# A change to a kernel

A Trainium2 kernel in raw Bass. Each change is traced through the code before it is run; then its result is given, and at the end why.

## The inputs

From the reference program:

~~~python
kernel_name = 'mk_flamingo_gated_d4_seqx_r8_059d29'
~~~

The reference program's inputs, by name, type and shape:

~~~text
x: float32 [16, 128, 128]
ctx_1024: float32 [16, 128, 128]
mask_BxS2_bk0: bool [16, 128]
mask_BxSxS2_ik1: int32 [16, 128, 128]
g_xattn: float32 [4]
g_ffn: float32 [4]
L0_xattn_wq: float32 [128, 128]
L0_xattn_wk: float32 [128, 128]
L0_xattn_wv: float32 [128, 128]
L0_xattn_wo: float32 [128, 128]
L0_ffn_router_w: float32 [8, 128]
L0_ffn_router_b: float32 [8]
L0_ffn_expert_w: float32 [8, 128, 128]
L0_ffn_expert_b: float32 [8, 128]
L1_xattn_Wq: float32 [1024, 128]
L1_xattn_Wk: float32 [1024, 128]
L1_xattn_Wv: float32 [1024, 128]
L1_xattn_Wu: float32 [128, 1024]
L1_xattn_bu: float32 [128]
L1_xattn_qn_w: float32 [64]
L1_xattn_qn_b: float32 [64]
L1_xattn_kn_w: float32 [64]
L1_xattn_kn_b: float32 [64]
L1_ffn_Wr: float32 [128, 8]
L1_ffn_br: float32 [8]
L1_ffn_W_up: float32 [4, 128, 341]
L1_ffn_b_up: float32 [4, 341]
L1_ffn_W_down: float32 [8, 341, 128]
L1_ffn_b_down: float32 [8, 128]
L2_xattn_Wq: float32 [128, 1024]
L2_xattn_Wkv: float32 [128, 2048]
L2_xattn_Wout: float32 [1024, 128]
L2_xattn_b_out: float32 [128]
L2_ffn_gate_w1: float32 [128, 128]
L2_ffn_gate_b1: float32 [128]
L2_ffn_gate_w2: float32 [8, 128]
L2_ffn_gate_b2: float32 [8]
L2_ffn_W1: float32 [512, 128]
L2_ffn_b1: float32 [512]
L2_ffn_W2: float32 [128, 512]
L2_ffn_b2: float32 [128]
L2_ffn_TW1: float32 [8, 512, 128]
L2_ffn_Tb1: float32 [8, 512]
L2_ffn_TW2: float32 [8, 128, 512]
L2_ffn_Tb2: float32 [8, 128]
L3_xattn_gamma: float32 [128]
L3_xattn_beta: float32 [128]
L3_ffn_Wq: float32 [128, 128]
L3_ffn_Wk: float32 [128, 128]
L3_ffn_Wv: float32 [128, 128]
L3_ffn_Wo: float32 [128, 128]
L3_ffn_bo: float32 [128]
L3_ffn_Wr: float32 [128, 8]
L3_ffn_We1: float32 [8, 128, 512]
L3_ffn_be1: float32 [8, 512]
L3_ffn_We2: float32 [8, 512, 128]
L3_ffn_be2: float32 [8, 128]
L3_ffn_ln1_g: float32 [128]
L3_ffn_ln1_b: float32 [128]
L3_ffn_ln2_g: float32 [128]
L3_ffn_ln2_b: float32 [128]
~~~

## The kernel

This version passes the check below. Parts that the changes do not touch are left out, as marked.

~~~python
from contextlib import ExitStack
import numpy as np
import concourse.bass as bass
from concourse import mybir
F32 = mybir.dt.float32
I32 = mybir.dt.int32
U32 = mybir.dt.uint32
U8 = mybir.dt.uint8
BF16 = mybir.dt.bfloat16
ALU = mybir.AluOpType
ACT = mybir.ActivationFunctionType
AX = mybir.AxisListType
B, S, D = 16, 128, 128
H = 16
# ... lines 15 to 19 left out
def await_count(engine, semaphore, count):
    engine.wait_ge(semaphore, count)
    if not isinstance(count, int):
        engine.nop(nofuse=True)
class Item:
    def __init__(self, turn, offset, unroll, total):
        self.turn, self.offset, self.unroll = turn, offset, unroll
        self.number = turn * unroll + offset
        self.alive = not isinstance(turn, int) or 0 <= self.number < total
# ... lines 29 to 39 left out
    def part(self, parts):
        return self.turn * (self.unroll // parts) + self.offset // parts, self.offset % parts
    def older_than(self, k):
        return not isinstance(self.turn, int) or self.number >= k
def sweep(engine, total, unroll, depth, body, rolled=True):
    head = min(-(-(depth + max(2, unroll)) // unroll) * unroll, total) if rolled else total
    def step(turn, phase):
        body(lambda lag: Item(turn, phase - lag, unroll, total))
    for n in range(head):
        step(n // unroll, n % unroll)
    if total > head:
        with engine.Fori(head // unroll, total // unroll) as turn:
            for phase in range(unroll):
                step(turn, phase)
    for n in range(total, total + depth):
        step(n // unroll, n % unroll)
# ... lines 56 to 141 left out
def stage_correlation(nc, k):
    with ExitStack() as ctx:
        sem = lambda what: nc.alloc_semaphore(f"cor_{what}")
        sb = lambda what, shape, dt=F32: ctx.enter_context(nc.sbuf_tensor(f"cor_{what}", shape, dt))
# ... lines 146 to 153 left out
        inverted, corr_kept = sem("inverted"), sem("corr_kept")
        maxed, indexed, gathered = sem("maxed"), sem("indexed"), sem("gathered")
        with nc.Block(no_gpsimd_drain=True) as block:
# ... lines 157 to 162 left out
            def _(pool):
                pool.wait_ge(k.loaded["ctx"], 16)
                def body(at):
# ... lines 166 to 173 left out
            def _(pe):
                pe.wait_ge(k.loaded["dft"], 16)
                pe.wait_ge(k.loaded["w0"], 16)
                def body(at):
# ... lines 178 to 199 left out
                    if b.alive:
# ... lines 201 to 207 left out
                        last.then_inc(inverted, 1)
                sweep(pe, B, 2, 2, body)
            @block.scalar
            def _(act):
                def body(at):
# ... lines 213 to 227 left out
                    if b.alive:
                        n, p = b.number, b.slot(2)
                        await_count(act, inverted, n + 1)
# ... lines 231 to 235 left out
            def _(dve):
                def body(at):
                    b = at(0)
                    if b.alive:
                        n, p = b.number, b.slot(2)
                        await_count(dve, keys_kept, n + 1)
                        if b.older_than(2):
                            await_count(dve, inverted, n - 1)
# ... lines 244 to 262 left out
        rows = sb("rows", [128, B * 8])
# ... lines 264 to 297 left out
        y_done, updated, summed = sem("y_done"), sem("updated"), sem("summed")
        v_bank, mix_bank, g_bank, y_bank = k.ps[0:2], k.ps[2:4], k.ps[4:6], k.ps[6:8]
        QUADS = B // 4
        with nc.Block(no_gpsimd_drain=True) as block:
            @block.tensor
            def _(pe):
# ... lines 304 to 319 left out
                for q in range(QUADS):
# ... lines 321 to 336 left out
                    last.then_inc(y_done, 1)
            @block.scalar
            def _(act):
                def keep_products(q):
# ... lines 341 to 346 left out
                    if q >= 2:
                        act.wait_ge(y_done, q - 1)
                    act.activation(g[:, p, :], g_bank[p][:, :], ACT.Copy).then_inc(g_kept, 1)
                keep_products(0)
                for q in range(QUADS):
                    p = q % 2
                    act.wait_ge(mix_turned, q + 1)
                    if q >= 2:
                        act.wait_ge(y_done, q - 1)
# ... lines 356 to 361 left out
            def _(dve):
                def mixing(q):
                    if q >= 2:
                        dve.wait_ge(mix_turned, q - 1)
                    dve.tensor_tensor(mix[:, q % 2, :].rearrange("p (b h c) -> p b h c", b=4, c=8),
                                      k.hmask.unsqueeze(1).unsqueeze(3).to_broadcast([128, 4, H, 8]),
                                      rows[:, q * 32:(q + 1) * 32].rearrange("p (b c) -> p b c", c=8)
                                      .unsqueeze(2).to_broadcast([128, 4, H, 8]), ALU.mult).then_inc(mixed, 1)
                mixing(0)
                mixing(1)
                for q in range(QUADS):
# ... lines 373 to 375 left out
                    dve.wait_ge(y_done, q + 1)
# ... lines 377 to 414 left out
def router_softmax(nc, k, name):
    with ExitStack() as ctx:
        top = ctx.enter_context(nc.sbuf_tensor(f"{name}_top", [128, B], F32))
        chain, shifted, exped = (nc.alloc_semaphore(f"{name}_{what}")
# ... lines 419 to 422 left out
        def _(dve):
# ... lines 424 to 429 left out
            dve.reciprocal(top[:, :], top[:, :]).then_inc(chain, 1)
# ... lines 431 to 436 left out
def gate_biases(nc, k, name):
    with ExitStack() as ctx:
        turned, kept, done = (nc.alloc_semaphore(f"{name}_gates_{what}") for what in ("turned", "kept", "done"))
# ... lines 440 to 491 left out
def add_experts_0(nc, k, moments):
    with ExitStack() as ctx:
# ... lines 494 to 499 left out
        means, meaned = ctx.enter_context(nc.sbuf_tensor("e0_means", [128, 2 * H], F32)), sem("meaned")
# ... lines 501 to 503 left out
        def _(pool):
            def body(at):
# ... lines 506 to 513 left out
        def _(pe):
            pe.wait_ge(k.loaded["w1"], 16)
            def body(at):
# ... lines 517 to 530 left out
        def _(dve):
            def body(at):
# ... lines 533 to 559 left out
def stage_head_attention(nc, k, name, wq, wk, wv, wo, bias_row, gate, qk_norm=None, key_mask=None):
    W = 64
    G = B * 4
# ... lines 563 to 569 left out
    with ExitStack() as ctx:
        sem = lambda what: nc.alloc_semaphore(f"{name}_{what}")
        sb = lambda what, shape, dt=F32: ctx.enter_context(nc.sbuf_tensor(f"{name}_{what}", shape, dt))
        xs, cs, cv = sb("xs", [128, 2, D]), sb("cs", [128, 2, D]), sb("cv", [128, 2, D])
        qT, kT = sb("qT", [128, 2, 8 * 128]), sb("kT", [128, 2, 8 * 128])
        va, oT = sb("va", [128, 2, H, W + 1]), sb("oT", [128, 2, 8 * 128])
        shifted, probs, pT = sb("shifted", [128, 2, 512]), sb("probs", [128, 2, 512]), sb("pT", [128, 2, 512])
        mx, rec, on = sb("mx", [128, 2, 4]), sb("rec", [128, 2, 4]), sb("on", [128, 2, 4, 2, W])
# ... lines 578 to 583 left out
        scored, maxed, subtracted, exped = sem("scored"), sem("maxed"), sem("subtracted"), sem("exped")
        p_turned, p_kept = sem("p_turned"), sem("p_kept")
        v_projected, v_kept, weighted = sem("v_projected"), sem("v_kept"), sem("weighted")
        inverted, o_normed, o_turned, o_kept = sem("inverted"), sem("o_normed"), sem("o_turned"), sem("o_kept")
        y_done = sem("y_done")
        norm = Norm(nc, ctx, name, k)
        score_bank, value_bank, qkt_bank, out_bank = [k.ps[0], k.ps[1]], k.ps[4], k.ps[6], k.ps[7]
        project_bank, turn_bank = ([k.ps[2], k.ps[3]], [k.ps[5]]) if qk_norm is not None else ([k.ps[5]], [k.ps[2], k.ps[3]])
# ... lines 592 to 594 left out
        def _(pool):
            pool.memset(va[:, :, :, W:W + 1], 1.0).then_inc(cleared, 1)
            def body(at):
# ... lines 598 to 608 left out
        def _(pe):
# ... lines 610 to 621 left out
            def values(i):
# ... lines 623 to 625 left out
                if i.older_than(1):
                    await_count(pe, o_normed, m)
# ... lines 628 to 631 left out
                last.then_inc(weighted, 1)
# ... lines 633 to 643 left out
            def turn_o(i, at):
                await_count(pe, o_normed, i.number + 2 - i.offset % 2)
# ... lines 646 to 651 left out
            def scores(i):
                m, (b, g), p = i.number, i.part(4), (i.offset // 4) % 2
                await_count(pe, qk_kept, 4 * b + (3 if g < 2 else 4))
                if i.older_than(2):
                    await_count(pe, subtracted, m)
# ... lines 657 to 662 left out
                for j in range(4):
                    at_pair = (2 * g + j) * 128
                    for a in range(2):
                        last = pe.matmul(score_bank[a][:, j * 128:(j + 1) * 128], qT[halves[a], p, at_pair:at_pair + 128],
                                         kT[halves[a], p, at_pair:at_pair + 128],
                                         start=key_mask is None, stop=key_mask is None or j == 3)
                        if j == 3:
                            last.then_inc(scored, 1)
            def output(i, at):
# ... lines 672 to 675 left out
                pe.matmul(y, k.ones[0:1, :], bias_row, start=True, stop=False)
                for j in range(8):
                    last = pe.matmul(y, oT[:, p, j * 128:(j + 1) * 128], wo[:, j * 128:(j + 1) * 128],
                                     start=False, stop=j == 7)
                last.then_inc(y_done, 1)
            def project_v(i, at):
                m, (b, g), p = i.number, i.part(4), (i.offset // 4) % 2
# ... lines 683 to 699 left out
            def project_qk(i):
                m, (b, g), p = i.number, i.part(4), (i.offset // 4) % 2
# ... lines 702 to 704 left out
                bank = project_bank[i.slot(projects)]
# ... lines 706 to 717 left out
            def body(at):
# ... lines 719 to 730 left out
                if at(lag["turn_x"]).ends_batch:
                    await_out_bank(at, ("turn_o", "out"))
                    norm.transpose(pe, batch_of(at(lag["turn_x"])), out_bank[:, 384:512])
# ... lines 734 to 737 left out
            sweep(pe, G, 8, depth, body, rolled=False)
        @block.scalar
        def _(act):
            act.preload_act_table_set(LOG_EXP)
            def square(i):
# ... lines 743 to 745 left out
                act.activation(sq[:, :], project_bank[i.slot(projects)][:, :], ACT.Square).then_inc(squared, 1)
            def keep_o(i):
                m, (b, g), p = i.number, i.part(4), (i.offset // 4) % 2
                await_count(act, o_turned, m + 1)
                if g == 0 and i.older_than(8):
                    await_count(act, y_done, b - 1)
                act.activation(oT[:, p, g * 256:(g + 1) * 256], out_bank[:, 0:256],
                               ACT.Copy).then_inc(o_kept, 1)
            def log_variance(i):
                v = ssq[:, i.slot(2), :]
                await_count(act, ssq_ready, i.number + 1)
                act.activation(v, v, ACT.Ln, bias=k.eps5[:, 0:1], scale=1.0 / W).then_inc(qk_logged, 1)
            def keep_qk(i):
                m, (b, g), p = i.number, i.part(4), (i.offset // 4) % 2
                await_count(act, qk_turned if qk_norm is not None else qk_projected, m + 1)
                bank = qkt_bank if qk_norm is not None else project_bank[i.slot(projects)]
                if g == 0 and i.older_than(8):
                    await_count(act, scored, 4 * b - 4)
                target = (qT if g < 2 else kT)[:, p, (g % 2) * 512:(g % 2) * 512 + 512]
# ... lines 765 to 775 left out
            def keep_p(i):
                m, p = i.number, i.slot(2)
                await_count(act, p_turned, m + 1)
                if i.older_than(2):
                    await_count(act, weighted, m - 1)
                act.activation(pT[:, p, :], turn_bank[i.slot(turns)][:, :], ACT.Copy).then_inc(p_kept, 1)
            def keep_v(i):
                m, (b, g), p = i.number, i.part(4), (i.offset // 4) % 2
                await_count(act, v_projected, m + 1)
                if g == 0 and i.older_than(8):
                    await_count(act, weighted, 4 * b - 4)
                if isinstance(m, int) and m < 4:
                    act.wait_ge(cleared, 1)
                act.activation(va[:, p, 4 * g:4 * g + 4, 0:W],
                               qkt_bank[:, 0:256].rearrange("p (h w) -> p h w", h=4),
                               ACT.Copy).then_inc(v_kept, 1)
            def exponentials(i):
                m, p = i.number, i.slot(2)
                await_count(act, subtracted, m + 1)
                if i.older_than(2):
                    await_count(act, p_turned, m - 1)
                act.activation(probs[:, p, :], shifted[:, p, :], ACT.Exp, scale=W ** -0.5).then_inc(exped, 1)
            def body(at):
                if at(lag["normalise"]).ends_batch:
                    norm.rstd(act, batch_of(at(lag["normalise"])))
# ... lines 801 to 816 left out
            sweep(act, G, 8, depth, body, rolled=False)
        @block.vector
        def _(dve):
            def head_sums(i):
# ... lines 821 to 823 left out
                dve.tensor_reduce(ssq[:, i.slot(2), :], sq[:, :].rearrange("p (h w) -> p h w", w=W), AX.X,
                                  ALU.add).then_inc(ssq_ready, 1)
            o = value_bank[:, 0:4 * (W + 1)].rearrange("p (h w) -> p h w", h=4)
            def invert_sums(i):
                m, p = i.number, i.slot(2)
                await_count(dve, weighted, m + 1)
                dve.reciprocal(rec[:, p, :], o[:, :, W:W + 1].rearrange("p h w -> p (h w)")).then_inc(inverted, 1)
            def normalise_o(i):
                m, p = i.number, i.slot(2)
                await_count(dve, inverted, m + 1)
                if i.older_than(4):
                    await_count(dve, o_turned, m - 2 - i.offset % 2)
                dve.tensor_tensor(on[:, i.offset // 2 % 2, :, i.offset % 2, :], o[:, :, 0:W],
                                  rec[:, p, :].unsqueeze(2).to_broadcast([128, 4, W]),
                                  ALU.mult).then_inc(o_normed, 1)
            def normalise_qk(i):
# ... lines 840 to 843 left out
                dve.tensor_tensor(qn[:, p, :].rearrange("p (h w) -> p h w", w=W),
                                  project_bank[i.slot(projects)][:, :].rearrange("p (h w) -> p h w", w=W),
                                  ssq[:, p, :].unsqueeze(2).to_broadcast([128, 8, W]),
                                  ALU.mult).then_inc(qk_normed, 1)
            def maxima(i):
                await_count(dve, scored, i.number + 1)
                dve.tensor_reduce(mx[:, i.slot(2), :], score_bank[i.slot(2)][:, :].rearrange("p (h s) -> p h s", h=4),
                                  AX.X, ALU.max).then_inc(maxed, 1)
            def subtract(i):
# ... lines 853 to 856 left out
                dve.tensor_tensor(shifted[:, p, :].rearrange("p (h s) -> p h s", h=4),
                                  score_bank[p][:, :].rearrange("p (h s) -> p h s", h=4),
                                  mx[:, p, :].unsqueeze(2).to_broadcast([128, 4, S]),
                                  ALU.subtract).then_inc(subtracted, 1)
            def body(at):
# ... lines 862 to 865 left out
                if at(lag["normalise"]).ends_batch:
                    norm.normalise(dve, batch_of(at(lag["normalise"])))
# ... lines 868 to 873 left out
                if at(lag["out"]).ends_batch:
                    b = batch_of(at(lag["out"]))
                    await_count(dve, y_done, b.number + 1)
                    norm.update(dve, b, out_bank[:, 256:384], k.tg[:, gate:gate + 1])
                if at(lag["turn_x"]).ends_batch:
                    norm.keep(dve, batch_of(at(lag["turn_x"])), out_bank[:, 384:512])
                if at(lag["values"]).alive:
                    normalise_o(at(lag["values"]))
            sweep(dve, G, 8, depth, body, rolled=False)
def batch_of(item):
    return Item(item.turn, item.offset // 4, item.unroll // 4, B)
def centre_projections(act, k, halves, means, meaned):
    W, HEADS = 64, 2 * H
    head = lambda tensor, h: tensor[:, h * W:(h + 1) * W]
    act.wait_ge(k.loaded["a1"], 16)
    for h in range(HEADS):
        act.activation(head(halves, h), head(k.a1, h), ACT.Identity, scale=-1.0 / W,
# ... lines 891 to 897 left out
def stage_attention_2(nc, k):
    with ExitStack() as ctx:
        mask_row = ctx.enter_context(nc.sbuf_tensor("mask_row", [128, B * S], BF16))
# ... lines 901 to 913 left out
def choose_tokens(nc, k, early):
    CAP = B * S // E
# ... lines 916 to 918 left out
    with ExitStack() as ctx:
        sem = lambda what: nc.alloc_semaphore(f"choice_{what}")
        sb = lambda what, shape, dt=F32: ctx.enter_context(nc.sbuf_tensor(f"choice_{what}", shape, dt))
        floor, cand = sb("floor", [128, E], I32), sb("cand", [128, TRIED + 1, E], I32)
        above = sb("above", [128, B, TRIED, E], BF16)
        ones_bf = sb("ones", [128, 128], BF16)
# ... lines 925 to 931 left out
        with nc.Block(no_gpsimd_drain=True) as block:
# ... lines 933 to 991 left out
            def _(pe):
# ... lines 993 to 1008 left out
                pe.matmul(k.ps[1][:, 0:128], k.ones, flat(over), start=True, stop=True)
                pe.matmul(k.ps[2][:, 0:128], k.ones, flat(same), start=True, stop=True)
# ... lines 1011 to 1018 left out
def expert_quads(nc, k, name, groups, blocks, per_group, up, up_bias, down, function, finish_of, wait_for,
                 early=None):
    READY = 0 if early is None else early.shape[1]
    width = per_group * D
# ... lines 1023 to 1025 left out
    ADDS = 4 * per_group
    with ExitStack() as ctx:
        sem = lambda what: nc.alloc_semaphore(f"{name}_{what}")
        hidden = ctx.enter_context(nc.sbuf_tensor(f"{name}_hidden", [128, 2, NB, 512], F32))
        up_done, hidden_ready, down_done, added = (sem("up_done"), sem("hidden_ready"), sem("down_done"),
                                                   sem("added"))
# ... lines 1032 to 1035 left out
        def is_ready(item):
            return isinstance(item.number, int) and item.number < READY
# ... lines 1038 to 1045 left out
        def _(pe):
            for w in wait_for:
                pe.wait_ge(k.loaded[w], 16)
            def body(at):
                i = at(0)
                if i.alive and not is_ready(i):
                    m, (q, g) = i.number, i.part(groups)
                    for f, rows in enumerate(blocks):
                        n = (m - READY) * NB + f
                        if not isinstance(n, int) or n >= UPS:
                            await_count(pe, hidden_ready, n - UPS + 1)
                        bank = up_bank_of(i, f)
                        pe.matmul(bank[0:rows, :], up(g, f), col(k.XNT, q, 512), start=True,
                                  stop=True).then_inc(up_done, 1)
                i = at(1)
                if i.alive:
                    m, (q, g), p = i.number, i.part(groups), i.slot(2)
# ... lines 1063 to 1065 left out
                    for j in range(4):
                        if i.older_than(1):
                            await_count(pe, added, m * ADDS - ADDS + (j + 1) * per_group)
                        for f, rows in enumerate(blocks):
                            last = pe.matmul(down_bank[j][:, 0:width], layer[0:rows, f, j * 128:(j + 1) * 128],
# ... lines 1071 to 1073 left out
            sweep(pe, 4 * groups, groups, finish.depth * pace + FINISH, body)
        @block.scalar
        def _(act):
            def body(at):
                i = at(0)
                if i.alive and not is_ready(i):
                    m, (q, g), p = i.number, i.part(groups), i.slot(2)
                    for f, rows in enumerate(blocks):
# ... lines 1082 to 1084 left out
                        act.activation(hidden[0:rows, p, f, :], up_bank_of(i, f)[0:rows, :], function,
                                       bias=up_bias(g, f)).then_inc(hidden_ready, 1)
                finish.scalar(act, batch_at(at))
            sweep(act, 4 * groups, groups, finish.depth * pace + FINISH, body)
        @block.vector
        def _(dve):
            def body(at):
                i = at(1)
                if i.alive:
                    m, (q, g) = i.number, i.part(groups)
                    for j in range(4):
                        await_count(dve, down_done, m * 4 + j + 1)
                        total = col(k.XN, 4 * q + j)
                        for e in range(per_group):
                            n = m * ADDS + j * per_group + e
                            if e:
                                await_count(dve, added, n)
                            elif i.older_than(1):
                                await_count(dve, added, n - ADDS + per_group)
                            dve.scalar_tensor_tensor(
                                out=total, in0=down_bank[j][:, e * D:(e + 1) * D],
                                scalar=gate_column(k, 4 * q + j, g * per_group + e), in1=total,
                                op0=ALU.mult, op1=ALU.add).then_inc(added, 1)
                finish.vector(dve, batch_at(at), turn_bank, added, ADDS * groups)
            sweep(dve, 4 * groups, groups, finish.depth * pace + FINISH, body)
class UpdateFinish:
# ... lines 1111 to 1120 left out
    def vector(self, dve, batch, bank, added, per_quad):
# ... lines 1122 to 1124 left out
        n, (q, _) = b.number, b.part(4)
        x = col(self.k.X, n)
        await_count(dve, added, q * per_quad + per_quad)
# ... lines 1128 to 1156 left out
def norm_pass(nc, k, name, moments):
    with ExitStack() as ctx:
        logged, rstd, normed, turned = (nc.alloc_semaphore(f"{name}_pass_{what}") for what in (
            "logged", "rstd", "normed", "turned"))
        block = ctx.enter_context(nc.Block(no_gpsimd_drain=True))
        bank = k.ps[0:4]
# ... lines 1163 to 1184 left out
def stage_modulated_mlp(nc, k):
    F, NM, J = 512, E + 1, 8
    R = NM * J
    CHUNKS, PER_CHUNK = 8, 4
    BANKS = CHUNKS * PER_CHUNK
    with ExitStack() as ctx:
        sem = lambda what: nc.alloc_semaphore(f"mod_{what}")
        sb = lambda what, shape, dt=F32: ctx.enter_context(nc.sbuf_tensor(f"mod_{what}", shape, dt))
# ... lines 1193 to 1203 left out
        def load_chunk(sp, n):
            rows = k.mod_weights[n * 4 * R:(n + 1) * 4 * R, :]
            sp.dma_start(slots[n % 5][0:R, :].rearrange("p (r f) -> p r f", r=4),
                         rows.rearrange("(r p) f -> p r f", p=R)).then_inc(loaded[n], 16)
        with nc.Block(no_gpsimd_drain=True) as block:
# ... lines 1209 to 1234 left out
            def _(act):
# ... lines 1236 to 1241 left out
                act.activation(gates[:, :], k.ps[4][0:NM, 0:B], ACT.Identity, scale=1.0 / S,
                               bias=k.modw[0:NM, 210:211]).then_inc(g_kept, 1)
                act.activation(gate_rows[:, :], k.ps[4][0:R, B:2 * B], ACT.Identity, scale=1.0 / S,
# ... lines 1245 to 1271 left out
        u_done, u_ready, y_done = sem("u_done"), sem("u_ready"), sem("y_done")
# ... lines 1273 to 1281 left out
        with nc.Block(no_gpsimd_drain=True) as block:
# ... lines 1283 to 1288 left out
            def _(pe):
# ... lines 1290 to 1324 left out
                for n in range(B):
# ... lines 1326 to 1334 left out
                    pe.matmul(y, k.ones[0:NM, :], col(row_bias, n), start=True, stop=False)
# ... lines 1336 to 1338 left out
                    last.then_inc(y_done, 1)
            @block.scalar
            def _(act):
# ... lines 1342 to 1344 left out
                def keep_w2(n):
                    act.wait_ge(turned2, n + 1)
                    if n >= 2:
                        act.wait_ge(y_done, n - 1)
                    act.activation(w2[:, n % 2, :], k.ps[6 + n % 2][:, :], ACT.Copy).then_inc(w2_ready, 1)
                def gelu(n):
                    act.wait_ge(u_done, n + 1)
                    if n >= 2:
                        act.wait_ge(y_done, n - 1)
# ... lines 1354 to 1366 left out
            def _(dve):
# ... lines 1368 to 1377 left out
                for n in range(B):
# ... lines 1379 to 1381 left out
                    dve.wait_ge(y_done, n + 1)
# ... lines 1383 to 1389 left out
def stage_masked_attention(nc, k):
    NEG = -9e15
    with ExitStack() as ctx:
        sem = lambda what: nc.alloc_semaphore(f"single_{what}")
        sb = lambda what, shape, dt=F32: ctx.enter_context(nc.sbuf_tensor(f"single_{what}", shape, dt))
        hidden_key, open_key, fill = sb("hidden_key", [128, 512]), sb("open_key", [128, 2, 512]), sb("fill", [128, 2, 512])
        logits, probs, pT = sb("logits", [128, 2, 512]), sb("probs", [128, 2, 512]), sb("pT", [128, 2, 512])
        mx, rec = sb("mx", [128, 2, 4]), sb("rec", [128, 2, 4])
# ... lines 1398 to 1401 left out
        scored, chain, shifted, exped = sem("scored"), sem("chain"), sem("shifted"), sem("exped")
        turned, kept, weighted, varied, logged, rstd = (sem(w) for w in ("turned", "kept", "weighted", "varied",
                                                                         "logged", "rstd"))
        with nc.Block(no_gpsimd_drain=True) as block:
# ... lines 1406 to 1430 left out
            def _(pe):
                for q in range(4):
# ... lines 1433 to 1436 left out
                    last.then_inc(scored, 1)
                for q in range(4):
# ... lines 1439 to 1452 left out
                    last.then_inc(weighted, 1)
            @block.scalar
            def _(act):
                act.preload_act_table_set(LOG_EXP)
                for q in range(4):
# ... lines 1458 to 1462 left out
                    if q >= 2:
                        act.wait_ge(weighted, q - 1)
# ... lines 1465 to 1471 left out
            def _(dve):
# ... lines 1473 to 1481 left out
                def softmax_rows(q):
                    p, l = q % 2, logits[:, q % 2, :]
                    dve.wait_ge(scored, q + 1)
# ... lines 1485 to 1492 left out
                def output(q):
                    p = q % 2
                    dve.wait_ge(exped, q + 1)
                    link(dve.tensor_reduce(rec[:, p, :], four(probs[:, p, :]), AX.X, ALU.add))
                    link(dve.reciprocal(rec[:, p, :], rec[:, p, :]))
                    dve.wait_ge(weighted, q + 1)
                    link(dve.tensor_tensor(four(o[:, p, :]), four(k.ps[6 + p][:, :]), wide(rec[:, p, :]), ALU.mult))
# ... lines 1500 to 1522 left out
                dve.tensor_scalar(k.affine3(1), k.affine3(1), k.tg[:, 3:4], None, ALU.mult).then_inc(scaled, 1)
                softmax_rows(0)
                softmax_rows(1)
                for q in range(4):
                    output(q)
                    if q + 2 < 4:
                        softmax_rows(q + 2)
                    if q:
                        add(q - 1)
                add(3)
# ... lines 1533 to 1546 stand in the diff
        mx, rec = sb("mx", [128, 2, 4]), sb("rec", [128, S])
        oT = sb("oT", [128, S])
        r1, stats, out = sb("r1", [128, D]), sb("stats", [128, 8]), sb("out", [128, 2, D])
        staged, cleared, own_ready = sem("staged"), sem("cleared"), sem("own_ready")
        projected, qkv_kept, k_spread = sem("projected"), sem("qkv_kept"), sem("k_spread")
        scored, maxed, subtracted, exped = sem("scored"), sem("maxed"), sem("subtracted"), sem("exped")
        p_turned, p_kept, weighted, inverted = sem("p_turned"), sem("p_kept"), sem("weighted"), sem("inverted")
        o_normed, y_done = sem("o_normed"), sem("y_done")
        added, summed, spread, logged, rstd = (sem(w) for w in ("added", "summed", "spread", "logged", "rstd"))
# ... lines 1556 to 1562 stand in the diff
            pool.memset(va[:, :, :], 0.0).then_inc(cleared, 1)
            pool.memset(ones[:, :], 0.0).then_inc(cleared, 1)
            pool.wait_ge(cleared, 2)
            pool.memset(ones[:, :].rearrange("p (j w) -> p j w", w=40)[:, :, 0:W], 1.0).then_inc(cleared, 1)
            def body(at):
                i = at(PROJECT)
                if i.alive and i.offset % 4 == 0:
                    b = batch_of(i)
                    if b.older_than(2):
                        await_count(pool, projected, b.number - 1)
                    pool.tensor_copy(xs[:, b.slot(2), :], col(k.XNT, b.number)).then_inc(staged, 1)
                i = at(BLOCKS)
                if i.alive and i.offset % 4 == 0:
                    b = batch_of(i)
                    n, p = b.number, b.slot(2)
                    await_count(pool, qkv_kept, n + 1)
                    if b.older_than(2):
                        await_count(pool, scored, 4 * n - 4)
                    elif n == 0:
                        pool.wait_ge(own_ready, 1)
                    pool.tensor_tensor(kD[:, p, :, :], kT[:, p, :].unsqueeze(1).to_broadcast([128, 4, S]),
                                       own[:, :].unsqueeze(2).to_broadcast([128, 4, S]), ALU.mult).then_inc(k_spread, 1)
                i = at(AFFINE)
                if i.alive and i.offset % 4 == 3:
                    b = batch_of(i)
                    n, p = b.number, b.slot(2)
                    await_count(pool, scaled_ready, n + 1)
                    if b.older_than(2):
                        await_count(pool, out_turned, n - 1)
                        await_count(pool, copied, n - 1)
                    pool.tensor_tensor(out[:, p, :], scaled[:, p, :], k.affine3(2), ALU.mult).then_inc(chain, 1)
                    await_count(pool, chain, n + 1)
# ... lines 1595 to 1601 stand in the diff
                pe.wait_ge(k.loaded[w], 16)
            def body(at):
                i = at(PROJECT)
                if i.alive and i.offset % 4 == 0:
                    b = batch_of(i)
                    n, p = b.number, b.slot(2)
# ... lines 1608 to 1630 stand in the diff
                    n, p = b.number, b.slot(2)
# ... lines 1632 to 1640 stand in the diff
                                last = pe.matmul(value_bank[32 * c:32 * c + 32, at_column:at_column + S],
                                                 stationary[:, first:first + 32], pT[:, p, c, j * 128:(j + 1) * 128],
                                                 start=j == 0, stop=j == 3, tile_position=(0, 32 * c))
                                if at_column and j == 3:
                                    last.then_inc(weighted, 1)
                i = at(TURN_P)
                if i.alive:
                    m, p = i.number, i.slot(2)
                    await_count(pe, exped, m + 1)
                    if i.older_than(2):
                        await_count(pe, p_kept, m - 1)
                    for j in range(4):
# ... lines 1653 to 1665 stand in the diff
                i = at(TURN_OUT)
# ... lines 1667 to 1675 stand in the diff
            def body(at):
                i = at(EXP)
                if i.alive:
                    m, p = i.number, i.slot(2)
                    await_count(act, subtracted, m + 1)
                    if i.older_than(2):
                        await_count(act, p_turned, m - 1)
                    act.activation(probs[:, p, :], shifted[:, p, :], ACT.Exp, scale=W ** -0.5).then_inc(exped, 1)
                i = at(KEEP_QKV)
                if i.alive and i.offset % 4 == 0:
                    b = batch_of(i)
                    n, p = b.number, b.slot(2)
                    await_count(act, projected, n + 1)
# ... lines 1689 to 1700 stand in the diff
                    b, v = batch_of(i), stats[:, 7:8]
                    await_count(act, spread, b.number + 1)
# ... lines 1703 to 1709 stand in the diff
                    await_count(act, p_turned, m + 1)
# ... lines 1711 to 1721 stand in the diff
                    bank = score_bank[i.offset % 4][:, :].rearrange("p (h s) -> p h s", h=4)
                    await_count(dve, scored, m + 2 - i.offset % 2)
                    dve.tensor_reduce(mx[:, p, :], bank, AX.X, ALU.max).then_inc(maxed, 1)
                i = at(NORMALISE)
                if i.alive and i.offset % 4 == 3:
                    b = batch_of(i)
                    n, p = b.number, b.slot(2)
                    await_count(dve, rstd, n + 1)
                    if b.older_than(2):
# ... lines 1731 to 1746 stand in the diff
                    await_count(dve, maxed, m + 1)
                    if i.older_than(2):
                        await_count(dve, exped, m - 1)
                    dve.tensor_tensor(shifted[:, p, :].rearrange("p (h s) -> p h s", h=4), score_bank[i.offset % 4][:, :].rearrange("p (h s) -> p h s", h=4),
                                      mx[:, p, :].unsqueeze(2).to_broadcast([128, 4, S]),
                                      ALU.subtract).then_inc(subtracted, 1)
                i = at(KEEP)
                if i.alive and i.offset % 4 == 3:
                    n = batch_of(i).number
                    await_count(dve, out_turned, n + 1)
                    dve.tensor_scalar(col(k.XNT, n), turned_out, 1.0, None, ALU.mult).then_inc(out_kept, 1)
                i = at(ADD)
                if i.alive and i.offset % 4 == 3:
                    n = batch_of(i).number
                    await_count(dve, y_done, n + 1)
                    dve.tensor_tensor(r1[:, :], y_bank, col(k.XN, n), ALU.add).then_inc(added, 1)
                    await_count(dve, added, n + 1)
# ... lines 1764 to 1770 stand in the diff
        best, first = sb("best", [128, 2, B]), sb("first", [128, B])
        hot, rest = sb("hot", [128, 2, B, E]), sb("rest", [128, B, E])
        weight = sb("weight", [128, 2, B])
        chain, shifted, exped = (nc.alloc_semaphore(f"two_{w}") for w in ("chain", "shifted", "exped"))
        block = ctx.enter_context(nc.Block(no_gpsimd_drain=True))
        wide = [128, B, E]
        @block.vector
        def _(dve):
            links = [0]
            def link(instruction):
# ... lines 1781 to 1798 left out
            link(dve.reciprocal(first[:, :], first[:, :]))
# ... lines 1800 to 1807 left out
class SumFinish:
# ... lines 1809 to 1818 left out
    def vector(self, dve, batch, bank, added, per_quad):
# ... lines 1820 to 1822 left out
        n, (q, _) = b.number, b.part(4)
        total = col(self.k.XN, n)
        await_count(dve, added, q * per_quad + per_quad)
# ... lines 1826 to 1835 left out
def stage_experts_3(nc, k):
# ... lines 1837 to 1841 left out
    with ExitStack() as ctx:
# ... lines 1843 to 1850 left out
        chain, logged, rstd, shifts, normed, scaled, base = (nc.alloc_semaphore(f"final_{w}") for w in (
# ... lines 1852 to 1897 left out
def flamingo_layers(nc, dram, out):
    k = Shared()
    with ExitStack() as ctx:
        def sb(name, shape, dt=F32):
            return ctx.enter_context(nc.sbuf_tensor(name, shape, dt))
        def sem(name):
            return nc.alloc_semaphore(name)
        k.ps = [ctx.enter_context(nc.psum_tensor(f"bank{i}", [128, BANK], F32)) for i in range(8)]
# ... lines 1906 to 1910 left out
        k.ones, k.before, k.jmask = consts[:, 153:281], consts[:, 281:409], consts[:, 409:417]
# ... lines 1912 to 1921 left out
        k.gateT, k.bias_blocks = sb("gateT", [128, S]), sb("bias_blocks", [128, B * D])
# ... lines 1923 to 1930 left out
        k.mask_ik1 = sb("mask_ik1", [128, B * S], I32)
        k.out1, k.out = k.ctx, out
        k.dram = dram
        k.mask_bk0 = sb("mask_bk0", [65, B * S], U8)
# ... lines 1935 to 1958 left out
def layouts(v):
    tok = lambda a: np.ascontiguousarray(np.transpose(a, (1, 0, 2)).reshape(S, B * D))
    feat = lambda a: np.ascontiguousarray(np.transpose(a, (2, 0, 1)).reshape(D, B * S))
# ... lines 1962 to 1964 left out
    t = np.arange(S)
    angle = 2 * np.pi * ((t[:, None] * t[None, :]) % S) / S
# ... lines 1967 to 1975 left out
    gate_b = np.concatenate([v["L2_ffn_gate_b2"], np.ones(1, f)])
# ... lines 1977 to 1980 left out
    out = {
        "x": tok(v["x"]), "ctx": cat(tok(v["ctx_1024"]), feat(v["ctx_1024"])),
        "gates": cat(bc(v["g_xattn"]), bc(v["g_ffn"])),
        "consts": cat(np.eye(128, dtype=f), (p[:, None] // 8 == np.arange(16)).astype(f),
                      np.broadcast_to(np.arange(8, dtype=f), (128, 8)), (128.0 + p % 8)[:, None].astype(f),
                      np.ones((128, 128), f), (p[:, None] < p[None, :]).astype(f),
                      (p[:, None] % 8 == np.arange(8)).astype(f)),
        "dft": cat((cos + sin).astype(f), (cos - sin).astype(f), cos.astype(f), (-sin).astype(f),
                   ((cos + sin) / S).astype(f)),
# ... lines 1990 to 1994 left out
        "mask_bk0": np.ascontiguousarray(v["mask_BxS2_bk0"]).reshape(1, B * S),
# ... lines 1996 to 2021 left out
def kernel(**inputs):
# ... lines 2023 to 2028 left out
    out = nc.dram_tensor("out_x", (S, B * D), F32, kind="ExternalOutput").ap()
    flamingo_layers(nc, drams, out)
    r = _run(nc, [{f"in_{name}": a for name, a in arrays.items()}], core_ids=[0])
    return np.transpose(r.results[0]["out_x"].reshape(S, B, D), (1, 0, 2))
~~~

## The check

Each version is built for the chip and then run in the instruction-level simulator with its race detector on. The run must end, and the outputs must be finite and agree with the reference within bounds. A version can fail by a data race, a semaphore race, a deadlock, NaN or inf, wrong values, a read of memory that it has not written, or a refusal by the build. The simulator fills memory that was never written with NaN and refuses most reads of bytes that still belong to an earlier tile. The race detector takes semaphore waits and drains, with what follows from them, as order. Queue order serves between TensorE's matmuls and transposes, except in the row-tile case below; on another engine it does not order a compute instruction's write after an earlier compute instruction's read, whatever the distance. It also counts as data races, when nothing orders them, two engines on one PSUM bank and 32-partition quadrant, reads included; two matmuls from different row tiles of one tiling mode into one bank and quadrant; and two Pool instructions in which different Q7 cores both read or both write the same 16 partitions, the cores being counted from each operand's start partition. A wait on an engine's compute instruction covers its earlier compute instructions. Most reads of SBUF or PSUM bytes last written under another tensor's name are refused, padding included.

## Change 1, to the kernel above

~~~diff
--- before.py
+++ after.py
@@ -1533,14 +1533,13 @@
         norm_pass(nc, k, "single", moments)
 def stage_block_attention(nc, k):
     G, W = B * 4, 8
-    PROJECT, KEEP_QKV, BLOCKS, SCORE, EXP, TURN_P, VALUES, NORM_O, OUT, ADD, NORMALISE, KEEP, TURN_OUT = \
-        0, 1, 2, 3, 5, 5, 6, 6, 7, 7, 8, 10, 10
-    AFFINE = 9
+    PROJECT, KEEP_QKV, BLOCKS, SCORE, EXP, TURN_P, KEEP_P, VALUES, NORM_O, OUT, ADD, NORMALISE, AFFINE, KEEP, TURN_OUT = \
+        0, 1, 2, 3, 5, 5, 6, 6, 8, 8, 9, 10, 11, 15, 15
     with ExitStack() as ctx:
         sem = lambda what: nc.alloc_semaphore(f"blk_{what}")
         sb = lambda what, shape, dt=F32: ctx.enter_context(nc.sbuf_tensor(f"blk_{what}", shape, dt))
         xs, qT, kT = sb("xs", [128, 2, D]), sb("qT", [128, 2, S]), sb("kT", [128, 2, S])
-        kD, va = sb("kD", [128, 2, 4, S]), sb("va", [128, 2, H * 40])
+        kD, va = sb("kD", [128, 2, 4, S]), sb("va", [128, 3, H * 40])
         own, ones = sb("own", [128, 4]), sb("ones", [128, 4 * 40])
         scaled = sb("scaled", [128, 2, D])
         shifted, probs, pT = sb("shifted", [128, 2, 512]), sb("probs", [128, 2, 512]), sb("pT", [128, 2, 4, 512])
@@ -1556,7 +1555,7 @@
         chain, scaled_ready, copied = sem("chain"), sem("scaled_ready"), sem("copied")
         out_ready, out_turned, out_kept = sem("out_ready"), sem("out_turned"), sem("out_kept")
         score_bank, turn_bank, value_bank, project_bank = k.ps[0:4], k.ps[4:6], k.ps[6], k.ps[7]
-        turned_out = y_bank = project_bank[:, 384:512]
+        turned_out, y_bank = project_bank[:, 384:512], value_bank[:, 256:384]
         block = ctx.enter_context(nc.Block(no_gpsimd_drain=True))
         @block.gpsimd
         def _(pool):
@@ -1595,7 +1594,7 @@
                     pool.tensor_tensor(out[:, p, :], out[:, p, :], k.affine3(3), ALU.add).then_inc(out_ready, 1)
                     await_count(pool, out_ready, n + 1)
                     pool.tensor_copy(col(k.out1, n), out[:, p, :]).then_inc(copied, 1)
-            sweep(pool, G, 8, TURN_OUT, body)
+            sweep(pool, G, 8, TURN_OUT, body, rolled=False)
         @block.tensor
         def _(pe):
             for w in ("w3", "bias3", "small3"):
@@ -1608,23 +1607,12 @@
                     await_count(pe, staged, n + 1)
                     if b.older_than(1):
                         await_count(pe, qkv_kept, n)
-                    if b.older_than(3):
-                        await_count(pe, added, n - 2)
+                    if b.older_than(5):
+                        await_count(pe, out_kept, n - 4)
                     pe.matmul(project_bank[:, 0:128], k.w3[:, 0:128], xs[:, p, :], start=True, stop=True)
                     pe.matmul(project_bank[:, 128:256], k.w3[:, 128:256], xs[:, p, :], start=True, stop=True)
                     pe.matmul(project_bank[:, 256:384], xs[:, p, :], k.w3[:, 256:384], start=True,
                               stop=True).then_inc(projected, 1)
-                i = at(SCORE)
-                if i.alive and i.offset % 2 == 0:
-                    m, (b, g), p = i.number, i.part(4), (i.offset // 4) % 2
-                    await_count(pe, k_spread, b + 1)
-                    if i.older_than(4):
-                        await_count(pe, subtracted, m - 2)
-                    for r in (g, g + 1):
-                        rows = slice(32 * r, 32 * r + 32)
-                        pe.matmul(score_bank[r][:, :], qT[rows, p, :],
-                                  kD[rows, p, :, :].rearrange("p h s -> p (h s)"), start=True,
-                                  stop=True).then_inc(scored, 1)
                 i = at(VALUES)
                 if i.alive and i.offset % 4 == 3:
                     b = batch_of(i)
@@ -1632,9 +1620,10 @@
                     await_count(pe, p_kept, 4 * n + 4)
                     if b.older_than(1):
                         await_count(pe, o_normed, n)
+                        await_count(pe, added, n)
                     else:
                         pe.wait_ge(cleared, 3)
-                    for at_column, stationary, per_group in ((0, va[:, p, :], 160), (S, ones[:, :], 0)):
+                    for at_column, stationary, per_group in ((0, va[:, n % 3, :], 160), (S, ones[:, :], 0)):
                         for j in range(4):
                             for c in range(4):
                                 first = c * per_group + 32 * j
@@ -1653,13 +1642,21 @@
                         last = pe.matmul(turn_bank[p][:, j * 128:(j + 1) * 128],
                                          probs[:, p, j * 128:(j + 1) * 128], k.ident, start=True, stop=True)
                     last.then_inc(p_turned, 1)
+                i = at(SCORE)
+                if i.alive and i.offset % 2 == 0:
+                    m, (b, g), p = i.number, i.part(4), (i.offset // 4) % 2
+                    await_count(pe, k_spread, b + 1)
+                    if i.older_than(4):
+                        await_count(pe, subtracted, m - 2)
+                    for r in (g, g + 1):
+                        rows = slice(32 * r, 32 * r + 32)
+                        pe.matmul(score_bank[r][:, :], qT[rows, p, :],
+                                  kD[rows, p, :, :].rearrange("p h s -> p (h s)"), start=True,
+                                  stop=True).then_inc(scored, 1)
                 i = at(OUT)
                 if i.alive and i.offset % 4 == 3:
                     b = batch_of(i)
                     await_count(pe, o_normed, b.number + 1)
-                    if b.older_than(1):
-                        await_count(pe, out_kept, b.number)
-                    await_count(pe, qkv_kept, min(b.number + 3, B) if isinstance(b.number, int) else b.number + 3)
                     pe.matmul(y_bank, k.ones[0:1, :], k.bias3[0:1, :], start=True, stop=False)
                     pe.matmul(y_bank, oT[:, :], k.w3[:, 384:512], start=False,
                               stop=True).then_inc(y_done, 1)
@@ -1667,9 +1664,11 @@
                 if i.alive and i.offset % 4 == 3:
                     b = batch_of(i)
                     await_count(pe, out_ready, b.number + 1)
-                    await_count(pe, qkv_kept, min(b.number + 4, B) if isinstance(b.number, int) else b.number + 4)
+                    await_count(pe, qkv_kept, min(b.number + 5, B))
+                    if b.older_than(1):
+                        await_count(pe, out_kept, b.number)
                     pe.transpose(turned_out, out[:, b.slot(2), :], k.ident).then_inc(out_turned, 1)
-            sweep(pe, G, 8, TURN_OUT, body)
+            sweep(pe, G, 8, TURN_OUT, body, rolled=False)
         @block.scalar
         def _(act):
             act.preload_act_table_set(LOG_EXP)
@@ -1689,12 +1688,13 @@
                     if b.older_than(2):
                         await_count(act, scored, 4 * n - 4)
                         await_count(act, k_spread, n - 1)
-                        await_count(act, weighted, 4 * n - 4)
+                        if b.older_than(3):
+                            await_count(act, weighted, 4 * n - 8)
                     elif n == 0:
                         act.wait_ge(cleared, 1)
                     act.activation(qT[:, p, :], project_bank[:, 0:128], ACT.Copy)
                     act.activation(kT[:, p, :], project_bank[:, 128:256], ACT.Copy)
-                    act.activation(va[:, p, :].rearrange("p (h w) -> p h w", w=40)[:, :, 0:W], project_bank[:, 256:384].rearrange("p (h w) -> p h w", w=W),
+                    act.activation(va[:, n % 3, :].rearrange("p (h w) -> p h w", w=40)[:, :, 0:W], project_bank[:, 256:384].rearrange("p (h w) -> p h w", w=W),
                                    ACT.Copy).then_inc(qkv_kept, 1)
                 i = at(NORMALISE)
                 if i.alive and i.offset % 4 == 3:
@@ -1703,7 +1703,7 @@
                     act.activation(v, v, ACT.Ln, bias=k.eps5[:, 1:2]).then_inc(logged, 1)
                     await_count(act, logged, b.number + 1)
                     act.activation(v, v, ACT.Exp, scale=-0.5).then_inc(rstd, 1)
-                i = at(TURN_P)
+                i = at(KEEP_P)
                 if i.alive:
                     m, p = i.number, i.slot(2)
                     (b, g), q = i.part(4), (i.offset // 4) % 2
@@ -1711,11 +1711,21 @@
                     if i.older_than(8):
                         await_count(act, weighted, 4 * b - 4)
                     act.activation(pT[:, q, g, :], turn_bank[p][:, :], ACT.Copy).then_inc(p_kept, 1)
-            sweep(act, G, 8, TURN_OUT, body)
+            sweep(act, G, 8, TURN_OUT, body, rolled=False)
         @block.vector
         def _(dve):
             dve.tensor_reduce(own[:, :], k.hmask.rearrange("p (r j) -> p j r", j=4), AX.X, ALU.add).then_inc(own_ready, 1)
             def body(at):
+                i = at(NORM_O)
+                if i.alive and i.offset % 4 == 3:
+                    b = batch_of(i)
+                    n = b.number
+                    await_count(dve, weighted, 4 * n + 4)
+                    dve.reciprocal(rec[:, :], value_bank[:, S:2 * S]).then_inc(inverted, 1)
+                    await_count(dve, inverted, n + 1)
+                    if b.older_than(1):
+                        await_count(dve, y_done, n)
+                    dve.tensor_tensor(oT[:, :], value_bank[:, 0:S], rec[:, :], ALU.mult).then_inc(o_normed, 1)
                 i = at(SCORE)
                 if i.alive:
                     m, p = i.number, i.slot(2)
@@ -1731,16 +1741,6 @@
                         await_count(dve, out_ready, n - 1)
                     dve.tensor_scalar(scaled[:, p, :], r1[:, :], stats[:, 6:7], stats[:, 7:8], ALU.subtract,
                                       ALU.mult).then_inc(scaled_ready, 1)
-                i = at(NORM_O)
-                if i.alive and i.offset % 4 == 3:
-                    b = batch_of(i)
-                    n = b.number
-                    await_count(dve, weighted, 4 * n + 4)
-                    dve.reciprocal(rec[:, :], value_bank[:, S:2 * S]).then_inc(inverted, 1)
-                    await_count(dve, inverted, n + 1)
-                    if b.older_than(1):
-                        await_count(dve, y_done, n)
-                    dve.tensor_tensor(oT[:, :], value_bank[:, 0:S], rec[:, :], ALU.mult).then_inc(o_normed, 1)
                 i = at(SCORE)
                 if i.alive:
                     m, p = i.number, i.slot(2)
@@ -1764,7 +1764,7 @@
                     dve.bn_stats(stats[:, 0:6], r1[:, :]).then_inc(summed, 1)
                     await_count(dve, summed, n + 1)
                     dve.bn_aggr(stats[:, 6:8], stats[:, 0:6]).then_inc(spread, 1)
-            sweep(dve, G, 8, TURN_OUT, body)
+            sweep(dve, G, 8, TURN_OUT, body, rolled=False)
 def choose_two(nc, k):
     with ExitStack() as ctx:
         sb = lambda what, shape: ctx.enter_context(nc.sbuf_tensor(f"two_{what}", shape, F32))
~~~

### Trace

1. Hunks in order.
   - Lags: KEEP_P=6 is new, and NORM_O=8, OUT=8, ADD=9, NORMALISE=10, AFFINE=11, KEEP=TURN_OUT=15. `va` goes from 2 to 3 slots.
   - `y_bank` moves from project_bank to `value_bank[:, 256:384]`.
   - All four sweeps (pool, PE, ACT, DVE) become `rolled=False`.
   - PROJECT waits `out_kept` n-4 from batch 5 in place of `added` n-2.
   - SCORE moves behind TURN_P on PE.
   - VALUES gains `added` n and reads `va[:, n % 3, :]`.
   - OUT loses its `out_kept` and `qkv_kept` waits. TURN_OUT waits `qkv_kept` min(b+5,B) and `out_kept` b.
   - KEEP_QKV waits `weighted` 4n-8 from batch 3.
   - The pT copy takes lag KEEP_P. NORM_O moves to the head of the DVE body.

2. Steps of batch b (G=64, item m at step m+lag):
   - PROJECT 4b, KEEP_QKV 4b+1, BLOCKS 4b+2.
   - SCORE 4b+3 and 4b+5, VALUES 4b+9, NORM_O and OUT 4b+11.
   - ADD 4b+12, NORMALISE 4b+13, AFFINE 4b+14, TURN_OUT and KEEP 4b+18.
   - The tail runs to step 64+14=78, and batch 15's TURN_OUT falls on 60+18=78, so nothing is cut off.
   - With `head = total`, every turn is an int, so `n % 3` and `min(b.number + 5, B)` are integer arithmetic. Negative offsets floor correctly in `offset // 4`: turn 2, offset -15 is number 1, and batch 2·2+(-4)=0.

3. Does project_bank still have two engines on it at once? Its users are PE PROJECT, ACT KEEP_QKV, PE TURN_OUT and DVE KEEP.
   - TURN_OUT c at step 4c+18 waits `qkv_kept` c+5, so batch c+4 (projected at 4c+16) has been read by ACT.
   - The next PROJECT is c+5 at 4c+20. It waits `out_kept` n-4 = c+1, so KEEP c has read.
   - KEEP_QKV c+5 waits `projected` c+6, which follows that PROJECT, so ACT and DVE reads never meet.
   - First trip: c=0 has TURN_OUT at 18, after PROJECT 4 (step 16), and PROJECT 5 is the first with `older_than(5)`. Middle, c=6: PROJECT 11 waits `out_kept` 7. Last, c=11 to 15: the wait is capped at 16 and no project follows.
   - Two successive TURN_OUTs are kept apart by `out_kept` b. The bank is ordered.

4. Does value_bank, now shared with y, collide?
   - VALUES n waits `o_normed` n and `added` n. `added` rises once per batch at the r1 add, so y of batch n-1 has been read.
   - NORM_O waits `weighted` 4n+4, and VALUES raises it four times per batch. OUT waits `o_normed` n+1, which covers both DVE reads of columns 0:256. ADD waits `y_done` n+1.
   - All accesses to the bank therefore alternate between PE and DVE by semaphores.
   - Bits: the Trainium skill's PSUM page says `first_mm` clears the whole bank on the written quadrants. The bias matmul with `start=True` comes after every values group has ended, and its `start=False` partner follows directly on PE. Values data is not cleared, and has been consumed by then.
   - Row tiles: VALUES uses `tile_position=(0, 32 * c)`, and the y matmuls start at partition 0. None uses another row tile.

5. Is the three-slot `va` safe?
   - KEEP_QKV n overwrites batch n-3. `weighted` 4n-8 equals 4(n-3)+4, so all four column tiles of that batch have ended. For n=3 it is 4.
   - n=0 waits `cleared` 1, and the memset of `va[:, :, :]` covers the third slot, padding included. Slots 1 and 2 are written by ACT after that same wait.
   - The reader uses the same `n % 3`. VALUES is ordered after KEEP_QKV n through `p_kept` 4n+4, a later ACT instruction.
   - Growth is 640·4 = 2560 bytes a partition. The other allocations are left out, so no total can be formed.

6. Could the new PE order with VALUES ahead of SCORE deadlock? Take step 4b+13.
   - PE: VALUES b+1 needs `p_kept` 4b+8, item 4b+7, which ACT copies at its step 4b+13, behind EXP, KEEP_QKV b+3 and NORMALISE b.
   - EXP item 4b+8 needs `subtracted` from DVE step 4b+11. KEEP_QKV b+3 needs `projected` from PE 4b+12 and `weighted` 4(b+3)-8 = 4b+4, which is VALUES b at 4b+9.
   - NORMALISE b needs `spread` b+1 from DVE 4b+12. The copy needs `p_turned` from PE 4b+12.
   - None of these asks for PE or DVE step 4b+13. VALUES also needs `added` b+1 from DVE 4b+12.
   - DVE 4b+13 then waits `scored` from PE, next waits `rstd` from the ACT step already shown free, then subtracts once `exped` comes from ACT's head EXP.

7. Other steps for cycles.
   - 4b+11: NORM_O heads DVE and needs PE 4b+9. PE issues SCORE, then OUT, which needs `o_normed`. DVE's maximum needs that SCORE, already ahead of OUT. It is free.
   - 4b+12: ADD needs `y_done` from 4b+11.
   - 4b+14: AFFINE needs `scaled_ready` from 4b+13 and `out_turned` b-1, whose TURN_OUT b-2 is at 4b+10.
   - 4b+18: TURN_OUT needs `out_ready` from 4b+14 and `qkv_kept` b+5 from ACT 4b+17. KEEP follows it.
   - PROJECT n needs KEEP n-5 at 4n-2. Every edge goes backward in steps or forward within one step without a cycle.

8. Single buffers under the stretched lags.
   - r1: ADD b+1 at 4b+16 overwrites what NORMALISE b read at 4b+13 on DVE, where queue order does not serve. ADD waits `y_done` b+2, from OUT b+1, which waited `o_normed` b+2 from DVE step 4b+15, issued after that read. Ordered.
   - stats: `bn_stats` follows the wait on `added` n+1, which covers earlier DVE work. ACT's in-place Ln and Exp ended before `rstd`.
   - oT: NORM_O waits `y_done` n. rec: its overwrite follows `weighted` 4n+4, whose VALUES waited `o_normed` n.
   - mx: the subtract of m-1 waits `maxed` m, issued after the subtract of m-2, so the slot is free for m.

9. Remaining reuse.
   - Turn bank: TURN_P m waits `p_kept` m-1, item m-2, copied at step m+4 before m+5.
   - pT: the copy waits `weighted` 4b-4, batch b-2.
   - Score banks: items m-4 and m-3 are subtracted at `subtracted` m-2.
   - `out`: AFFINE waits `out_turned` n-1 and `copied` n-1. `scaled`: the wait is `out_ready` n-1.
   - XNT: KEEP n follows `out_turned`, which descends from pool's staging copy.

10. Weighing. The riskiest new access is the y accumulation in value_bank, closed by `await_count(pe, added, n)` with `await_count(pe, o_normed, b.number + 1)`. Next is the longer-lived turned output in project_bank, closed by `await_count(pe, out_kept, n - 4)`. No race, cycle or stale slot was found. The unseen SBUF total remains a small doubt. The forecast is a pass.

Verdict before the run: it passes the check (chance of passing: 90 in 100).

### Result

The version passed the check. It also gave the right result on a Trainium2 chip.

## Why change 1 passed

A near version failed with a data race:

~~~text
PsumBankConflict: PSUM bank conflict (core 0): PE WRITE(bank7) and the earlier DVE READ(bank7) both use PSUM bank 7, partitions 0-31, and nothing orders them: the earlier instruction is DVE instruction #1959 and engine PE is only synchronized with DVE instructions through #1958.
Prior Instruction I-17113 : DVE TensorScalarPtr wait:S[blk_out_turned]>=15 out=[dt.float32@XNT_set+1792:[[2048, 128], [1, 128]]] in=[dt.float32@bank7_set+384:[[512, 128], [1, 128]], 1] op0=AluOpType.mult reverse0=False op1=AluOpType.bypass reverse1=False apply_transpose=False is_tensor_scalar_addr=False is_scalar_tensor_tensor=False is_tensor_tensor_scan=False negate_second_output=False  update:S[blk_out_kept]++1
[cut]
~~~

From that version to this one:

~~~diff
--- before.py
+++ after.py
@@ -1666,4 +1666,6 @@
                     await_count(pe, out_ready, b.number + 1)
                     await_count(pe, qkv_kept, min(b.number + 5, B))
+                    if b.older_than(1):
+                        await_count(pe, out_kept, b.number)
                     pe.transpose(turned_out, out[:, b.slot(2), :], k.ident).then_inc(out_turned, 1)
             sweep(pe, G, 8, TURN_OUT, body, rolled=False)
~~~

The weakest place is `turned_out`, columns 384:512 of `project_bank` (bank 7). It stays in one buffer while KEEP moves to lag 15. In the last batches no PROJECT follows, so `await_count(pe, out_kept, n - 4)`, whose last instance (n = 15) asks for 11, no longer holds PE back, and `min(b.number + 5, B)` stays at 16 from batch 11 on.

The near version lacked `await_count(pe, out_kept, b.number)` before `pe.transpose(turned_out, ...)`. Its message names a DVE read of bank 7 that waits `blk_out_turned` >= 15 and writes XNT at offset 1792 = 14·128. That is KEEP of batch 14. PE was synchronized with DVE only through the instruction before it. The message prints no PE instruction; the likely one is batch 15's transpose, whose wait on `out_ready` 16 comes from Pool and reaches back only to DVE work issued before that KEEP. With the line, batch 15's transpose waits for `out_kept` 15, which KEEP 14 raises.

The rule is the checker's bank rule, shown by the message; the PSUM page says the same of the chip.

Elsewhere y in `value_bank` is held by `await_count(pe, added, n)`, and `va` by `weighted` 4n-8.

The trace in hindsight. The forecast was right. Step 3 decided it: it names the capped wait with no project following and closes that with `out_kept` b, the very line the near version lacked. Step 10, however, ranked the y accumulation as the riskiest access and cited `n - 4` for project_bank; that wait does not cover the last batches.

Step 3 is true in "Last, c=11 to 15: the wait is capped at 16 and no project follows": at c=11 the value is 16 with or without the cap, and PROJECT 15, at step 60, is ahead of that TURN_OUT at step 62. Step 2's steps recount correctly, 78 included.

The SBUF doubt left open in steps 5 and 10 is settled by the build. The pool, `rstd` and XNT remarks in steps 6 to 9 are argued briefly; the run bears them out.

To carry over. When a software pipeline is deepened around a single PSUM region, check the drain, where later producers have stopped and capped waits no longer grow: each overwrite must still be ordered after the previous reader, by a wait that covers that read.
